# First version of a raw two-layer GNN kernel: sorted-edge segment max and mean through chunked runs, with hand-written semaphores across five engines

A Trainium2 kernel in raw Bass, reviewed for correctness before it was run.

## The reference

~~~python
import numpy as np
import jax
import jax.numpy as jnp
def _softmax(x, axis=-1):
    return jax.nn.softmax(x, axis=axis)
def _gelu(x):
    return jax.nn.gelu(x, approximate=True)
def _silu(x):
    return jax.nn.silu(x)
def _sigmoid(x):
    return jax.nn.sigmoid(x)
def _layernorm(x, axis=-1, eps=1e-05):
    m = jnp.mean(x, axis=axis, keepdims=True)
    v = jnp.var(x, axis=axis, keepdims=True)
    return (x - m) / jnp.sqrt(v + eps)
def _scatter_add(tgt, idx, src, axis=0):
    return tgt.at[idx].add(src)
def _segment_sum(src, seg, n):
    return jax.ops.segment_sum(src, seg, n)
kernel_name = 'mk_gnn_resnorm_d2_gnn_r32_619fd0'
def setup_inputs(seed: int=0):
    np.random.seed(seed)
    _w = jnp.asarray
    def _rec_inputs():
        import jax
        import jax.numpy as jnp
        _gk = jax.random.key(seed)
        x = -0.000202 + 1 * jax.random.normal(jax.random.fold_in(_gk, 1), (3125, 128), jnp.float32)
        src = jax.random.randint(jax.random.fold_in(_gk, 2), (100000,), 0, 3125, jnp.int32)
        dst = jax.random.randint(jax.random.fold_in(_gk, 3), (100000,), 0, 3125, jnp.int32)
        _o = jnp.argsort(dst, stable=True)
        src = src[_o]
        dst = dst[_o]
        edge_weight = jax.random.uniform(jax.random.fold_in(_gk, 13), (100000,), jnp.float32, 0.0, 1)
        return (x, src, dst, edge_weight)
    x, src, dst, edge_weight = _rec_inputs()
    def _L0_gnn_setup():
        import jax, jax.numpy as jnp
        import numpy as np
        N_NODES = 50000
        N_EDGES = 25000
        HID = 128
        key = jax.random.key(seed)
        ks = jax.random.split(key, 10)
        s_msg = 1.0 / np.sqrt(2 * HID + 1)
        s_u1 = 1.0 / np.sqrt(2 * HID)
        s_u2 = 1.0 / np.sqrt(HID)
        return {'z': jax.random.normal(ks[0], (N_NODES, HID), dtype=jnp.float32), 'edge_weight': jax.random.uniform(ks[1], (N_EDGES,), dtype=jnp.float32), 'edge_src': jax.random.randint(ks[2], (N_EDGES,), 0, N_NODES), 'edge_dst': jax.random.randint(ks[3], (N_EDGES,), 0, N_NODES), 'Wm': jax.random.normal(ks[4], (2 * HID + 1, HID), dtype=jnp.float32) * s_msg, 'bm': jax.random.normal(ks[5], (HID,), dtype=jnp.float32) * s_msg, 'W1': jax.random.normal(ks[6], (2 * HID, HID), dtype=jnp.float32) * s_u1, 'b1': jax.random.normal(ks[7], (HID,), dtype=jnp.float32) * s_u1, 'W2': jax.random.normal(ks[8], (HID, HID), dtype=jnp.float32) * s_u2, 'b2': jax.random.normal(ks[9], (HID,), dtype=jnp.float32) * s_u2}
    _L0_gnn_all = _L0_gnn_setup()
    _L0_gnn_in = {k: v for k, v in _L0_gnn_all.items() if k in ('Wm', 'bm', 'W1', 'b1', 'W2', 'b2')}
    del _L0_gnn_all
    def _L1_gnn_setup():
        import jax, jax.numpy as jnp
        import numpy as np
        N_NODES = 50000
        N_EDGES = 25000
        IN_CH, HID_CH, OUT_CH = (128, 256, 128)
        def _glorot(key, shape):
            fan_in, fan_out = (shape[1], shape[0])
            lim = float(np.sqrt(6.0 / (fan_in + fan_out)))
            return jax.random.uniform(key, shape, jnp.float32, -lim, lim)
        def _sage_conv(x, src, dst, Wl, bl, Wr, n_nodes):
            msg = x[src]
            agg = jax.ops.segment_sum(msg, dst, num_segments=n_nodes)
            deg = jax.ops.segment_sum(jnp.ones((src.shape[0],), x.dtype), dst, num_segments=n_nodes)
            mean = agg / jnp.maximum(deg, 1.0)[:, None]
            return mean @ Wl.T + bl + x @ Wr.T
        key = jax.random.key(seed)
        ks = jax.random.split(key, 8)
        x = jax.random.normal(ks[0], (N_NODES, IN_CH), jnp.float32)
        edge_index = jax.random.randint(ks[1], (2, N_EDGES), 0, N_NODES, jnp.int64)
        return {'x': x, 'edge_index': edge_index, 'W1l': _glorot(ks[2], (HID_CH, IN_CH)), 'b1l': jnp.zeros((HID_CH,), jnp.float32), 'W1r': _glorot(ks[3], (HID_CH, IN_CH)), 'W2l': _glorot(ks[4], (OUT_CH, HID_CH)), 'b2l': jnp.zeros((OUT_CH,), jnp.float32), 'W2r': _glorot(ks[5], (OUT_CH, HID_CH))}
    _L1_gnn_all = _L1_gnn_setup()
    _L1_gnn_in = {k: v for k, v in _L1_gnn_all.items() if k in ('W1l', 'b1l', 'W1r', 'W2l', 'b2l', 'W2r')}
    del _L1_gnn_all
    return {'x': x, 'src': src, 'dst': dst, 'edge_weight': edge_weight, 'L0_gnn_Wm': _L0_gnn_in['Wm'], 'L0_gnn_bm': _L0_gnn_in['bm'], 'L0_gnn_W1': _L0_gnn_in['W1'], 'L0_gnn_b1': _L0_gnn_in['b1'], 'L0_gnn_W2': _L0_gnn_in['W2'], 'L0_gnn_b2': _L0_gnn_in['b2'], 'L1_gnn_W1l': _L1_gnn_in['W1l'], 'L1_gnn_b1l': _L1_gnn_in['b1l'], 'L1_gnn_W1r': _L1_gnn_in['W1r'], 'L1_gnn_W2l': _L1_gnn_in['W2l'], 'L1_gnn_b2l': _L1_gnn_in['b2l'], 'L1_gnn_W2r': _L1_gnn_in['W2r']}
def reference(x, src, dst, edge_weight, L0_gnn_Wm, L0_gnn_bm, L0_gnn_W1, L0_gnn_b1, L0_gnn_W2, L0_gnn_b2, L1_gnn_W1l, L1_gnn_b1l, L1_gnn_W1r, L1_gnn_W2l, L1_gnn_b2l, L1_gnn_W2r):
    import jax
    import jax.numpy as jnp
    def _L0_gnn_ref(z, edge_weight, edge_src, edge_dst, Wm, bm, W1, b1, W2, b2):
        import jax, jax.numpy as jnp
        import numpy as np
        N_NODES = 50000
        N_EDGES = 25000
        HID = 128
        n, H = z.shape
        Wd, Ws, ww = (Wm[:H], Wm[H:2 * H], Wm[2 * H])
        msgs = z[edge_dst] @ Wd + z[edge_src] @ Ws + edge_weight[:, None] * ww[None, :] + bm
        agg = jax.ops.segment_max(msgs, edge_dst, num_segments=n)
        deg = jax.ops.segment_sum(jnp.ones_like(edge_weight), edge_dst, num_segments=n)
        agg = jnp.where(deg[:, None] > 0, agg, jnp.zeros((), dtype=z.dtype))
        W1a, W1b = (W1[:H], W1[H:])
        hidden = jax.nn.relu(z @ W1a + agg @ W1b + b1)
        return hidden @ W2 + b2
    def _L1_gnn_ref(x, edge_index, W1l, b1l, W1r, W2l, b2l, W2r):
        import jax, jax.numpy as jnp
        import numpy as np
        N_NODES = 50000
        N_EDGES = 25000
        IN_CH, HID_CH, OUT_CH = (128, 256, 128)
        def _glorot(key, shape):
            fan_in, fan_out = (shape[1], shape[0])
            lim = float(np.sqrt(6.0 / (fan_in + fan_out)))
            return jax.random.uniform(key, shape, jnp.float32, -lim, lim)
        def _sage_conv(x, src, dst, Wl, bl, Wr, n_nodes):
            msg = x[src]
            agg = jax.ops.segment_sum(msg, dst, num_segments=n_nodes)
            deg = jax.ops.segment_sum(jnp.ones((src.shape[0],), x.dtype), dst, num_segments=n_nodes)
            mean = agg / jnp.maximum(deg, 1.0)[:, None]
            return mean @ Wl.T + bl + x @ Wr.T
        src, dst = (edge_index[0], edge_index[1])
        n = x.shape[0]
        h = _sage_conv(x, src, dst, W1l, b1l, W1r, n)
        h = jax.nn.relu(h)
        out = _sage_conv(h, src, dst, W2l, b2l, W2r, n)
        return out
    edge_index = jnp.stack([src, dst])
    x = _layernorm(x + _L0_gnn_ref(x, edge_weight, src, dst, L0_gnn_Wm, L0_gnn_bm, L0_gnn_W1, L0_gnn_b1, L0_gnn_W2, L0_gnn_b2), axis=-1)
    x = _layernorm(x + _L1_gnn_ref(x, edge_index, L1_gnn_W1l, L1_gnn_b1l, L1_gnn_W1r, L1_gnn_W2l, L1_gnn_b2l, L1_gnn_W2r), axis=-1)
    return x
_drawn_inputs = setup_inputs
def setup_inputs(seed=0):
    import zlib
    import numpy as np
    out = dict(_drawn_inputs(seed))
    spreads = {'L1_gnn_b1l': (0.0, 0.1), 'L1_gnn_b2l': (0.0, 0.1)}
    factors = {'edge_weight': 8.0}
    for name, (base, spread) in spreads.items():
        noise = np.random.default_rng([zlib.crc32(name.encode()), seed]).standard_normal(out[name].shape)
        drawn = base * np.exp(spread * noise) if base else spread * noise
        out[name] = jnp.asarray(drawn.astype(out[name].dtype))
    for name, factor in factors.items():
        out[name] = (out[name] * factor).astype(out[name].dtype)
    return out
~~~

## The kernel

A first version; none has passed the check yet.

The kernel computes two residual GNN layers with layer norm over 3125 nodes and 100000 edges sorted by destination. Each partition takes a chunk of 784 consecutive edges. Three gather passes fetch source rows by indirect DMA, form running max or sum along the chunk, and dump the runs to DRAM. A scan over chunk ends supplies the carry for nodes that straddle chunks.
After each pass the node results are gathered back in groups of four tiles. The dense products, activations and normalisation then run as a skewed software pipeline over PE, ACT, DVE and the SP load and store queue. Linear parts are moved outside the max and the mean, so each edge needs only one gathered row per pass.

~~~python
import concourse.bass as bass
from concourse import mybir
from contextlib import ExitStack
P = 128
N = 3125
F = 128
HID2 = 256
E = 100000
NT = -(-N // P)
LASTN = N - (NT - 1) * P
BS = 7
NB = 4
RING = NB * BS
ROUNDS = -(-E // (P * RING))
CHUNK = ROUNDS * RING
FULL = E // CHUNK
TAIL = E - FULL * CHUNK
NODST = 4095.0
BIG = 1.7e38
ROWS = P * CHUNK
GROUPS = [(t, min(4, NT - t)) for t in range(0, NT, 4)]
NG = len(GROUPS)
EPS = 1e-5
def skewed(stages):
    for s in range(NG + max(o for o, _ in stages)):
        for off, stage in sorted(stages, key=lambda x: -x[0]):
            if 0 <= s - off < NG:
                stage(s - off)
def gnn_kernel(nc, x, src, dst, w, Wm, bm, W1, b1, W2, b2, W1lT, b1l, W1rT, W2lT, b2l, W2rT, out):
    f32, i32 = mybir.dt.float32, mybir.dt.int32
    ALU, ACT = mybir.AluOpType, mybir.ActivationFunctionType
    def dram(name, shape, dt=f32):
        return nc.dram_tensor(name, shape, dt, kind="Internal").ap()
    zs_d = dram("zs_d", [NT * P, F])
    x1_d = dram("x1_d", [NT * P, F])
    g_d = dram("g_d", [NT * P, F])
    r_d = dram("r_d", [NT * P, F])
    xT_d = dram("xT_d", [P, NT * P])
    x1T_d = dram("x1T_d", [P, NT * P])
    dst_d = dram("dst_d", [P, CHUNK])
    run_d = [dram(f"run_d{q}", [ROWS + P, F]) for q in range(3)]
    ctx = ExitStack()
    with ctx:
        def sb(name, shape, dt=f32):
            return ctx.enter_context(nc.sbuf_tensor(name, shape, dt))
        def sem(name):
            return ctx.enter_context(nc.semaphore(name))
        src_i = sb("src_i", [P, CHUNK], i32)
        dst_i = sb("dst_i", [P, CHUNK], i32)
        dst_f = sb("dst_f", [P, CHUNK])
        w_s = sb("w_s", [P, CHUNK])
        same = sb("same", [P, CHUNK])
        keep = sb("keep", [P, CHUNK])
        gath = sb("gath", [P, RING, F])
        runs = sb("runs", [P, RING, F])
        idx = sb("idx", [P, RING], i32)
        ident = sb("ident", [P, P])
        shift = sb("shift", [P, P])
        wrap = sb("wrap", [P, P])
        ones = sb("ones", [P, P])
        zero = sb("zero", [P, P])
        eps = sb("eps", [P, 1])
        node_i = sb("node_i", [P, NT], i32)
        node = sb("node", [P, NT])
        diag = sb("diag", [P, 2, P])
        ends = sb("ends", [P, 2, P])
        cont = sb("cont", [P, P])
        whole = sb("whole", [P, P])
        ma = sb("ma", [P, 2, P])
        mb = sb("mb", [P, 2, P])
        junk = sb("junk", [P, CHUNK])
        above = sb("above", [P, NT])
        above_i = sb("above_i", [P, NT], i32)
        cnt = sb("cnt", [P, NT])
        end = sb("end", [P, NT])
        begin = sb("begin", [P, NT])
        pend = sb("pend", [P, NT])
        tmp = sb("tmp", [P, 4, NT])
        has = sb("has", [P, NT])
        scale = sb("scale", [P, NT])
        idx_end = sb("idx_end", [P, NT], i32)
        idx_car = sb("idx_car", [P, NT], i32)
        carry = sb("carry", [P, 2, P])
        carry_n = sb("carry_n", [P, F])
        wm = sb("wm", [P, 2, F])
        ww = sb("ww", [P, F])
        rows = sb("rows", [1, 3, F])
        w1 = sb("w1", [P, 2, F])
        w2 = sb("w2", [P, F])
        cols = sb("cols", [P, 3])
        w1l = sb("w1l", [P, HID2])
        w1r = sb("w1r", [P, HID2])
        w2l = sb("w2l", [P, 2, F])
        w2r = sb("w2r", [P, 2, F])
        tT = sb("tT", [P, 2, 512])
        tN = sb("tN", [P, 2, 4, F])
        agg = sb("agg", [P, 2, 4, F])
        aggT = sb("aggT", [P, 2, 512])
        hidT = sb("hidT", [P, 2, 2, 512])
        yv = sb("yv", [P, 2, 4, F])
        yo = sb("yo", [P, 2, 4, F])
        yT = sb("yT", [P, 2, 512])
        st = sb("st", [P, 2, 4, 6])
        mv = sb("mv", [P, 2, 4, 2])
        sd = sb("sd", [P, 2, 4])
        rs = sb("rs", [P, 2, 4])
        bank = [ctx.enter_context(nc.psum_tensor(f"bank{i}", [P, 512], f32)) for i in range(8)]
        clean = sem("clean")
        l_src, l_dst, l_w, l_x, l_par = (sem(n) for n in ("l_src", "l_dst", "l_w", "l_x", "l_par"))
        consts = sem("consts")
        order = sem("order")
        dst_ready, dst_stored = sem("dst_ready"), sem("dst_stored")
        diag_ready, ends_ps, above_ready = sem("diag_ready"), sem("ends_ps"), sem("above_ready")
        chunk_in = [sem(f"chunk_in{i}") for i in range(4)]
        chunk_used = sem("chunk_used")
        end_ready, begin_ps, idx_ready, masks_ready = sem("end_ready"), sem("begin_ps"), sem("idx_ready"), sem("masks_ready")
        x_T, x_Ts, zs_ps, zs_sb = sem("x_T"), sem("x_Ts"), sem("zs_ps"), sem("zs_sb")
        xT_st = [sem(f"xT_st{i}") for i in range(2)]
        zs_st = [sem(f"zs_st{i}") for i in range(2)]
        filled = [sem(f"filled{q}") for q in range(3)]
        stepped = [sem(f"stepped{q}") for q in range(3)]
        landed = [[sem(f"landed{q}_{b}") for b in range(NB)] for q in range(3)]
        dumped = [[sem(f"dumped{q}_{b}") for b in range(NB)] for q in range(3)]
        last_T = [sem(f"last_T{q}") for q in range(3)]
        car_sc = [sem(f"car_sc{q}") for q in range(3)]
        car_T = [sem(f"car_T{q}") for q in range(3)]
        car_sb = [sem(f"car_sb{q}") for q in range(3)]
        car_st = [sem(f"car_st{q}") for q in range(3)]
        res_in = [[sem(f"res_in{q}_{i}") for i in range(2)] for q in range(3)]
        grp_in = [[sem(f"grp_in{q}_{i}") for i in range(2)] for q in range(3)]
        zd_ps = sem("zd_ps")
        agg_sb = [sem(f"agg_sb{q}") for q in range(3)]
        agg_T = [sem(f"agg_T{q}") for q in range(2)]
        agg_Ts = [sem(f"agg_Ts{q}") for q in range(2)]
        hid_ps = [sem(f"hid_ps{q}") for q in range(2)]
        hid_sb = [sem(f"hid_sb{q}") for q in range(2)]
        o_ps = [sem(f"o_ps{q}") for q in range(2)]
        var_sb = [sem(f"var_sb{q}") for q in range(3)]
        sd_sb = [sem(f"sd_sb{q}") for q in range(3)]
        y_sb = [sem(f"y_sb{q}") for q in range(3)]
        y_st = [[sem(f"y_st{q}_{i}") for i in range(2)] for q in range(3)]
        y_T, y_Ts = sem("y_T"), sem("y_Ts")
        yT_st = [sem(f"yT_st{i}") for i in range(2)]
        block = ctx.enter_context(nc.Block())
        def tiled(table, t, m):
            return table[t * P:(t + m) * P, :].rearrange("(t p) f -> p t f", p=P)
        def run_rows(q):
            return run_d[q][0:ROWS, :].rearrange("(p k) f -> p k f", k=CHUNK)
        runs_flat = runs[:, :, :].rearrange("p k f -> p (k f)")
        def chunk_buf(t):
            return runs_flat[:, (t % 4) * CHUNK:(t % 4 + 1) * CHUNK]
        @block.sync
        def _(sp):
            sp.wait_ge(clean, 4)
            for tile, table, s in ((dst_i, dst, l_dst), (src_i, src, l_src), (w_s, w, l_w)):
                sp.dma_start(tile[0:FULL, :], table[0:FULL * CHUNK].rearrange("(p k) -> p k", k=CHUNK)).then_inc(s, 16)
                sp.dma_start(tile[FULL:FULL + 1, 0:TAIL], table[FULL * CHUNK:E].rearrange("(p k) -> p k", p=1)).then_inc(s, 16)
            sp.dma_start(gath[:, 0:NT - 1, :], x[0:(NT - 1) * P, :].rearrange("(t p) f -> p t f", p=P)).then_inc(l_x, 16)
            sp.dma_start(gath[0:LASTN, NT - 1, :], x[(NT - 1) * P:N, :]).then_inc(l_x, 16)
            sp.wait_ge(dst_ready, 1)
            sp.dma_start(dst_d[:, :], dst_f[:, :]).then_inc(dst_stored, 16)
            for g, (t, m) in enumerate(GROUPS):
                sp.wait_ge(x_Ts, g + 1)
                sp.dma_start(xT_d[:, t * P:(t + m) * P], tT[:, g % 2, 0:m * P]).then_inc(xT_st[g % 2], 16)
                sp.wait_ge(zs_sb, g + 1)
                sp.dma_start(tiled(zs_d, t, m), yo[:, g % 2, 0:m, :]).then_inc(zs_st[g % 2], 16)
            def gather_pass(q):
                def turn(i):
                    for b in range(NB):
                        sp.wait_ge(stepped[q], i * RING + (b + 1) * BS)
                        sp.dma_start(run_rows(q)[:, bass.ds(i * RING + b * BS, BS), :],
                                     runs[:, b * BS:(b + 1) * BS, :]).then_inc(dumped[q][b], 16)
                with sp.Fori(0, ROUNDS) as i:
                    turn(i)
                sp.wait_ge(car_sb[q], 1)
                sp.dma_start(run_d[q][ROWS:ROWS + P, :], carry_n[:, :]).then_inc(car_st[q], 16)
            def load_group(q, tableT, table):
                def stage(g):
                    t, m = GROUPS[g]
                    if g >= 2:
                        sp.wait_ge(hid_ps[q], g - 1)
                        sp.wait_ge(var_sb[q], g - 1)
                    sp.dma_start(tT[:, g % 2, 0:m * P], tableT[:, t * P:(t + m) * P]).then_inc(grp_in[q][g % 2], 16)
                    if q == 0 and m + t == NT:
                        sp.dma_start(tN[0:LASTN, g % 2, 0, :], x[t * P:N, :]).then_inc(grp_in[q][g % 2], 16)
                    else:
                        sp.dma_start(tN[:, g % 2, 0:m, :], tiled(table, t, m)).then_inc(grp_in[q][g % 2], 16)
                return stage
            gather_pass(0)
            for i in range(2):
                sp.wait_ge(xT_st[i], 16 * len(range(i, NG, 2)))
                sp.wait_ge(zs_st[i], 16 * len(range(i, NG, 2)))
            def store_x1(g):
                t, m = GROUPS[g]
                sp.wait_ge(y_sb[0], g + 1)
                sp.dma_start(tiled(x1_d, t, m), yo[:, g % 2, 0:m, :]).then_inc(y_st[0][g % 2], 16)
            def store_x1T(g):
                t, m = GROUPS[g]
                sp.wait_ge(y_Ts, g + 1)
                sp.dma_start(x1T_d[:, t * P:(t + m) * P], yT[:, g % 2, 0:m * P]).then_inc(yT_st[g % 2], 16)
            skewed([(0, load_group(0, xT_d, x)), (4, store_x1), (5, store_x1T)])
            gather_pass(1)
            for i in range(2):
                sp.wait_ge(y_st[0][i], 16 * len(range(i, NG, 2)))
                sp.wait_ge(yT_st[i], 16 * len(range(i, NG, 2)))
            def store_gr(g):
                t, m = GROUPS[g]
                sp.wait_ge(y_sb[1], g + 1)
                sp.dma_start(tiled(g_d, t, m), yo[:, g % 2, 0:m, :]).then_inc(y_st[1][g % 2], 16)
                sp.dma_start(tiled(r_d, t, m), yv[:, g % 2, 0:m, :]).then_inc(y_st[1][g % 2], 16)
            skewed([(0, load_group(1, x1T_d, x1_d)), (4, store_gr)])
            gather_pass(2)
            for i in range(2):
                sp.wait_ge(y_st[1][i], 32 * len(range(i, NG, 2)))
            def load_r(g):
                t, m = GROUPS[g]
                if g >= 2:
                    sp.wait_ge(var_sb[2], g - 1)
                sp.dma_start(tN[:, g % 2, 0:m, :], tiled(r_d, t, m)).then_inc(grp_in[2][g % 2], 16)
            def store_out(g):
                t, m = GROUPS[g]
                sp.wait_ge(y_sb[2], g + 1)
                if t + m < NT:
                    sp.dma_start(tiled(out, t, m), yo[:, g % 2, 0:m, :]).then_inc(y_st[2][g % 2], 16)
                else:
                    sp.dma_start(out[t * P:N, :], yo[0:LASTN, g % 2, 0, :]).then_inc(y_st[2][g % 2], 16)
            skewed([(0, load_r), (2, store_out)])
            for i in range(2):
                sp.wait_ge(y_st[2][i], 16 * len(range(i, NG, 2)))
        @block.scalar
        def _(act):
            for tile, table in (
                (wm[:, :, :], Wm[0:2 * F, :].rearrange("(a p) f -> p a f", p=P)),
                (ww[:, :], Wm[2 * F:2 * F + 1, :].broadcast_to([P, F])),
                (rows[0:1, 0, :], bm.rearrange("(a f) -> a f", a=1)),
                (rows[0:1, 1, :], b2.rearrange("(a f) -> a f", a=1)),
                (rows[0:1, 2, :], b2l.rearrange("(a f) -> a f", a=1)),
                (w1[:, :, :], W1.rearrange("(a p) f -> p a f", p=P)),
                (w2[:, :], W2),
                (cols[:, 0:1], b1.rearrange("(p a) -> p a", a=1)),
                (cols[:, 1:2], b1l[0:P].rearrange("(p a) -> p a", a=1)),
                (cols[:, 2:3], b1l[P:2 * P].rearrange("(p a) -> p a", a=1)),
                (w1l[:, :], W1lT), (w1r[:, :], W1rT),
                (w2l[:, :, :], W2lT.rearrange("(a p) f -> p a f", p=P)),
                (w2r[:, :, :], W2rT.rearrange("(a p) f -> p a f", p=P)),
            ):
                act.dma_start(tile, table).then_inc(l_par, 16)
            for g, (t, m) in enumerate(GROUPS):
                act.wait_ge(x_T, g + 1)
                if g >= 2:
                    act.wait_ge(zs_ps, g - 1)
                    act.wait_ge(xT_st[g % 2], 16 * (g // 2))
                nc.scalar.copy(tT[:, g % 2, 0:m * P], bank[g % 2][:, 0:m * P]).then_inc(x_Ts, 1)
            def gather_pass(q):
                def turn(i, first):
                    for b in range(NB):
                        if not first:
                            act.wait_ge(stepped[q], (i - 1) * RING + (b + 1) * BS)
                        last = nc.scalar.copy(idx[:, b * BS:(b + 1) * BS], src_i[:, bass.ds(i * RING + b * BS, BS)])
                        if q == 0:
                            for j in range(BS):
                                last = nc.scalar.activation(gath[:, b * BS + j, :], ww[:, :], ACT.Copy,
                                                            scale=w_s[:, bass.ds(i * RING + b * BS + j, 1)])
                        last.then_inc(filled[q], 1)
                turn(0, True)
                with act.Fori(1, ROUNDS) as i:
                    turn(i, False)
            def root(q):
                def stage(g):
                    m = GROUPS[g][1]
                    act.wait_ge(var_sb[q], g + 1)
                    if g >= 2:
                        act.wait_ge(y_sb[q], g - 1)
                    nc.scalar.activation(sd[:, g % 2, 0:m], mv[:, g % 2, 0:m, 1], ACT.Sqrt,
                                         bias=eps[:, :]).then_inc(sd_sb[q], 1)
                return stage
            def copy_aggT(q):
                def stage(g):
                    m = GROUPS[g][1]
                    act.wait_ge(agg_T[q], g + 1)
                    if g >= 2:
                        act.wait_ge(hid_ps[q], g - 1)
                    nc.scalar.copy(aggT[:, g % 2, 0:m * P], bank[2][:, 0:m * P]).then_inc(agg_Ts[q], 1)
                return stage
            def relu(q, halves):
                def stage(g):
                    m = GROUPS[g][1]
                    act.wait_ge(hid_ps[q], g + 1)
                    if g >= 2:
                        act.wait_ge(o_ps[q], g - 1)
                    for a in range(halves):
                        last = nc.scalar.activation(hidT[:, g % 2, a, 0:m * P], bank[3 + a][:, 0:m * P], ACT.Relu,
                                                    bias=cols[:, q + a:q + a + 1])
                    last.then_inc(hid_sb[q], 1)
                return stage
            def copy_x1T(g):
                m = GROUPS[g][1]
                act.wait_ge(y_T, g + 1)
                if g >= 2:
                    act.wait_ge(yT_st[g % 2], 16 * (g // 2))
                nc.scalar.copy(yT[:, g % 2, 0:m * P], bank[7][:, 0:m * P]).then_inc(y_Ts, 1)
            act.wait_ge(l_par, 16 * 14)
            act.wait_ge(l_src, 32)
            act.wait_ge(l_w, 32)
            gather_pass(0)
            skewed([(1, copy_aggT(0)), (2, relu(0, 1)), (3, root(0)), (5, copy_x1T)])
            gather_pass(1)
            skewed([(1, copy_aggT(1)), (2, relu(1, 2))])
            gather_pass(2)
            skewed([(1, root(2))])
        @block.gpsimd
        def _(pool):
            nc.gpsimd.iota(node_i[:, :], pattern=[[P, NT]], base=0, channel_multiplier=1).then_inc(consts, 1)
            pool.wait_ge(clean, 5)
            nc.gpsimd.affine_select(out=ident[:, :], in_=ident[:, :], compare_op=ALU.not_equal, fill=1.0, base=0,
                                    pattern=[[-1, P]], channel_multiplier=1).then_inc(consts, 1)
            nc.gpsimd.affine_select(out=shift[:, :], in_=shift[:, :], compare_op=ALU.not_equal, fill=1.0, base=1,
                                    pattern=[[-1, P]], channel_multiplier=1).then_inc(consts, 1)
            nc.gpsimd.affine_select(out=wrap[:, :], in_=wrap[:, :], compare_op=ALU.not_equal, fill=1.0, base=P - 1,
                                    pattern=[[1, P]], channel_multiplier=-1).then_inc(consts, 1)
            pool.wait_ge(above_ready, 1)
            pool.wait_ge(dst_stored, 16)
            for t in range(NT):
                if t >= 4:
                    pool.wait_ge(chunk_used, t - 3)
                pool.indirect_dma_start(chunk_buf(t), None, dst_d[:, :],
                                        bass.IndirectOffsetOnAxis(ap=above_i[:, t:t + 1], axis=0)).then_inc(chunk_in[t % 4], 16)
            def gather_pass(q, table):
                def turn(i):
                    for b in range(NB):
                        pool.wait_ge(filled[q], i * NB + b + 1)
                        for j in range(b * BS, (b + 1) * BS):
                            pool.indirect_dma_start(gath[:, j, :], None, table,
                                                    bass.IndirectOffsetOnAxis(ap=idx[:, j:j + 1], axis=0),
                                                    compute_op=ALU.add if q == 0 else ALU.bypass).then_inc(landed[q][b], 16)
                with pool.Fori(0, ROUNDS) as i:
                    turn(i)
                for b in range(NB):
                    pool.wait_ge(dumped[q][b], 16 * ROUNDS)
                pool.wait_ge(idx_ready, 1)
                pool.wait_ge(stepped[q], CHUNK)
                pool.wait_ge(car_st[q], 16)
                for g, (t0, m) in enumerate(GROUPS):
                    for t in range(t0, t0 + m):
                        pool.indirect_dma_start(gath[:, t, :], None, run_d[q][:, :],
                                                bass.IndirectOffsetOnAxis(ap=idx_end[:, t:t + 1], axis=0)).then_inc(res_in[q][g % 2], 16)
                        pool.indirect_dma_start(runs[:, t, :], None, run_d[q][:, :],
                                                bass.IndirectOffsetOnAxis(ap=idx_car[:, t:t + 1], axis=0)).then_inc(res_in[q][g % 2], 16)
            for i in range(2):
                pool.wait_ge(zs_st[i], 16 * len(range(i, NG, 2)))
            gather_pass(0, zs_d[:, :])
            for i in range(2):
                pool.wait_ge(y_st[0][i], 16 * len(range(i, NG, 2)))
            gather_pass(1, x1_d[:, :])
            for i in range(2):
                pool.wait_ge(y_st[1][i], 32 * len(range(i, NG, 2)))
            gather_pass(2, g_d[:, :])
        @block.vector
        def _(dve):
            made = [0]
            def link(ins):
                made[0] += 1
                ins.then_inc(order, 1)
                dve.wait_ge(order, made[0])
            nc.vector.memset(dst_i[:, :], int(NODST)).then_inc(clean, 1)
            nc.vector.memset(src_i[:, :], 0).then_inc(clean, 1)
            nc.vector.memset(w_s[:, :], 0.0).then_inc(clean, 1)
            nc.vector.memset(gath[:, NT - 1, :], 0.0).then_inc(clean, 1)
            nc.vector.memset(ident[:, :], 0.0)
            nc.vector.memset(shift[:, :], 0.0)
            nc.vector.memset(wrap[:, :], 0.0).then_inc(clean, 1)
            nc.vector.memset(ones[:, :], 1.0)
            nc.vector.memset(zero[:, :], 0.0)
            nc.vector.memset(tN[:, :, :, :], 0.0)
            nc.vector.memset(same[:, 0:1], 0.0)
            nc.vector.memset(cont[:, 0:1], 0.0)
            nc.vector.memset(whole[:, 0:1], 0.0)
            link(nc.vector.memset(eps[:, :], EPS))
            dve.wait_ge(l_dst, 32)
            nc.vector.tensor_copy(dst_f[:, :], dst_i[:, :]).then_inc(dst_ready, 1)
            dve.wait_ge(dst_ready, 1)
            dve.wait_ge(consts, 4)
            nc.vector.tensor_scalar(diag[:, 0, :], ident[:, :], dst_f[:, 0:1], None, ALU.mult)
            nc.vector.tensor_scalar(diag[:, 1, :], ident[:, :], dst_f[:, CHUNK - 1:CHUNK], None, ALU.mult).then_inc(diag_ready, 1)
            nc.vector.tensor_copy(node[:, :], node_i[:, :])
            link(nc.vector.tensor_tensor(same[:, 1:CHUNK], dst_f[:, 1:CHUNK], dst_f[:, 0:CHUNK - 1], ALU.is_equal))
            link(nc.vector.tensor_scalar(keep[:, :], same[:, :], 2 * BIG, -BIG, ALU.mult, ALU.add))
            dve.wait_ge(ends_ps, 1)
            link(nc.vector.tensor_copy(ends[:, :, :], bank[4][:, 0:2 * P].rearrange("p (a c) -> p a c", a=2)))
            for t in range(NT):
                last = nc.vector.tensor_scalar(junk[:, 0:P], ends[:, 1, :], node[:, t:t + 1], None,
                                               ALU.is_le, ALU.add, accum_out=above[:, t:t + 1])
                link(last)
            nc.vector.tensor_copy(above_i[:, :], above[:, :]).then_inc(above_ready, 1)
            nc.vector.tensor_tensor(cont[:, 1:P], ends[:, 0, 1:P], ends[:, 1, 0:P - 1], ALU.is_equal)
            link(nc.vector.tensor_tensor(whole[:, 1:P], ends[:, 0, 0:P - 1], ends[:, 1, 0:P - 1], ALU.is_equal))
            nc.vector.tensor_copy(mb[:, 1, :], cont[:, :])
            link(nc.vector.tensor_tensor(ma[:, 1, :], cont[:, :], whole[:, :], ALU.mult))
            nc.vector.tensor_scalar(mb[:, 0, :], cont[:, :], 2 * BIG, -BIG, ALU.mult, ALU.add)
            link(nc.vector.tensor_scalar(ma[:, 0, :], ma[:, 1, :], 2 * BIG, -BIG, ALU.mult, ALU.add))
            for g, (t, m) in enumerate(GROUPS):
                dve.wait_ge(zs_ps, g + 1)
                if g >= 2:
                    dve.wait_ge(zs_st[g % 2], 16 * (g // 2))
                nc.vector.tensor_copy(yo[:, g % 2, 0:m, :],
                                      bank[2 + g % 2][:, 0:m * P].rearrange("p (t f) -> p t f", f=F)).then_inc(zs_sb, 1)
            for t in range(NT):
                dve.wait_ge(chunk_in[t % 4], 16 * (t // 4 + 1))
                nc.vector.tensor_scalar(junk[:, :], chunk_buf(t), node[:, t:t + 1], None, ALU.is_le, ALU.add,
                                        accum_out=cnt[:, t:t + 1]).then_inc(chunk_used, 1)
                dve.wait_ge(chunk_used, t + 1)
            nc.vector.tensor_scalar(tmp[:, 0, :], cnt[:, :], 0.0, None, ALU.is_equal)
            nc.vector.scalar_tensor_tensor(end[:, :], above[:, :], float(CHUNK), cnt[:, :], ALU.mult, ALU.add).then_inc(end_ready, 1)
            dve.wait_ge(end_ready, 1)
            nc.vector.tensor_scalar(tmp[:, 1, :], end[:, :], -1.0, 0.0, ALU.add, ALU.max)
            link(nc.vector.tensor_tensor(pend[:, :], above[:, :], tmp[:, 0, :], ALU.subtract))
            dve.wait_ge(begin_ps, 1)
            link(nc.vector.tensor_copy(begin[:, :], bank[4][:, 0:NT]))
            nc.vector.tensor_copy(idx_end[:, :], tmp[:, 1, :])
            link(nc.vector.tensor_tensor(tmp[:, 2, :], end[:, :], begin[:, :], ALU.subtract))
            nc.vector.tensor_scalar(has[:, :], tmp[:, 2, :], 0.0, None, ALU.is_gt)
            link(nc.vector.tensor_scalar(tmp[:, 3, :], tmp[:, 2, :], 1.0, None, ALU.max))
            link(nc.vector.reciprocal(tmp[:, 0, :], tmp[:, 3, :]))
            nc.vector.tensor_tensor(scale[:, :], tmp[:, 0, :], has[:, :], ALU.mult)
            link(nc.vector.scalar_tensor_tensor(tmp[:, 1, :], pend[:, :], float(CHUNK), begin[:, :], ALU.mult, ALU.is_gt))
            link(nc.vector.tensor_tensor(tmp[:, 2, :], tmp[:, 1, :], pend[:, :], ALU.mult))
            link(nc.vector.tensor_scalar(tmp[:, 3, :], tmp[:, 2, :], float(ROWS), None, ALU.add))
            nc.vector.tensor_copy(idx_car[:, :], tmp[:, 3, :]).then_inc(idx_ready, 1)
            def gather_pass(q):
                op0, op1 = (ALU.min, ALU.max) if q == 0 else (ALU.mult, ALU.add)
                mask = keep if q == 0 else same
                v = 0 if q == 0 else 1
                link(nc.vector.memset(runs[:, RING - 1, :], 0.0))
                def turn(i, first):
                    for b in range(NB):
                        dve.wait_ge(landed[q][b], 16 * BS * i + 16 * BS)
                        if not first:
                            dve.wait_ge(dumped[q][b], 16 * i)
                        for j in range(b * BS, (b + 1) * BS):
                            if not (first and j == 0):
                                dve.wait_ge(stepped[q], i * RING + j)
                            nc.vector.scalar_tensor_tensor(
                                runs[:, j, :], runs[:, (j - 1) % RING, :], mask[:, bass.ds(i * RING + j, 1)],
                                gath[:, j, :], op0, op1).then_inc(stepped[q], 1)
                turn(0, True)
                with dve.Fori(1, ROUNDS) as i:
                    turn(i, False)
                dve.wait_ge(last_T[q], 1)
                nc.vector.memset(carry[:, 0, 0:1], -BIG if q == 0 else 0.0)
                link(nc.vector.tensor_tensor(carry[:, 0, 1:P], bank[4][:, 0:P - 1], mb[:, v, 1:P], op0))
                nc.vector.tensor_tensor_scan(carry[:, 1, :], ma[:, v, :], carry[:, 0, :], 0.0, op0, op1).then_inc(car_sc[q], 1)
                dve.wait_ge(car_T[q], 1)
                nc.vector.tensor_copy(carry_n[:, :], bank[5][:, 0:F]).then_inc(car_sb[q], 1)
            def joined(q, g):
                dve.wait_ge(res_in[q][g % 2], 32 * sum(m for _, m in GROUPS[g % 2:g + 1:2]))
            def per_node(v, t, m):
                return v[:, t:t + m].unsqueeze(2).broadcast_to([P, m, F])
            def join0(g):
                t, m = GROUPS[g]
                joined(0, g)
                dve.wait_ge(zd_ps, g + 1)
                if g >= 2:
                    dve.wait_ge(agg_T[0], g - 1)
                a = agg[:, g % 2, 0:m, :]
                link(nc.vector.tensor_tensor(a, gath[:, t:t + m, :], runs[:, t:t + m, :], ALU.max))
                link(nc.vector.tensor_tensor(a, a, bank[g % 2][:, 0:m * P].rearrange("p (t f) -> p t f", f=F), ALU.add))
                nc.vector.tensor_tensor(a, a, per_node(has, t, m), ALU.mult).then_inc(agg_sb[0], 1)
            def stats(q, g):
                m = GROUPS[g][1]
                for j in range(m):
                    last = nc.vector.bn_stats(st[:, g % 2, j, :], yv[:, g % 2, j, :])
                link(last)
                for j in range(m):
                    last = nc.vector.bn_aggr(mv[:, g % 2, j, :], st[:, g % 2, j, :])
                last.then_inc(var_sb[q], 1)
            def residual0(g):
                m = GROUPS[g][1]
                dve.wait_ge(o_ps[0], g + 1)
                dve.wait_ge(grp_in[0][g % 2], 32 * (g // 2 + 1))
                if g >= 2:
                    dve.wait_ge(y_sb[0], g - 1)
                link(nc.vector.tensor_tensor(yv[:, g % 2, 0:m, :], bank[5 + g % 2][:, 0:m * P].rearrange("p (t f) -> p t f", f=F),
                                             tN[:, g % 2, 0:m, :], ALU.add))
                stats(0, g)
            def norm(q):
                def stage(g):
                    m = GROUPS[g][1]
                    dve.wait_ge(sd_sb[q], g + 1)
                    if g >= 2:
                        dve.wait_ge(y_st[q][g % 2], 16 * (g // 2))
                        if q == 0:
                            dve.wait_ge(y_T, g - 1)
                    link(nc.vector.reciprocal(rs[:, g % 2, 0:m], sd[:, g % 2, 0:m]))
                    for j in range(m):
                        last = nc.vector.tensor_scalar(yo[:, g % 2, j, :], yv[:, g % 2, j, :], mv[:, g % 2, j, 0:1],
                                                       rs[:, g % 2, j:j + 1], ALU.subtract, ALU.mult)
                    last.then_inc(y_sb[q], 1)
                return stage
            def join1(g):
                t, m = GROUPS[g]
                joined(1, g)
                if g >= 2:
                    dve.wait_ge(agg_T[1], g - 1)
                a = agg[:, g % 2, 0:m, :]
                link(nc.vector.tensor_tensor(a, gath[:, t:t + m, :], runs[:, t:t + m, :], ALU.add))
                nc.vector.tensor_tensor(a, a, per_node(scale, t, m), ALU.mult).then_inc(agg_sb[1], 1)
            def take1(g):
                m = GROUPS[g][1]
                dve.wait_ge(o_ps[1], g + 1)
                dve.wait_ge(grp_in[1][g % 2], 32 * (g // 2 + 1))
                if g >= 2:
                    dve.wait_ge(y_st[1][g % 2], 32 * (g // 2))
                nc.vector.tensor_copy(yo[:, g % 2, 0:m, :], bank[5][:, 0:m * P].rearrange("p (t f) -> p t f", f=F))
                nc.vector.tensor_tensor(yv[:, g % 2, 0:m, :], bank[6][:, 0:m * P].rearrange("p (t f) -> p t f", f=F),
                                        tN[:, g % 2, 0:m, :], ALU.add).then_inc(y_sb[1], 1)
                dve.wait_ge(y_sb[1], g + 1)
                nc.vector.memset(st[:, g % 2, 0, 0:1], 0.0).then_inc(var_sb[1], 1)
            def join2(g):
                t, m = GROUPS[g]
                joined(2, g)
                dve.wait_ge(grp_in[2][g % 2], 16 * (g // 2 + 1))
                if g >= 2:
                    dve.wait_ge(y_sb[2], g - 1)
                link(nc.vector.tensor_tensor(agg[:, g % 2, 0:m, :], gath[:, t:t + m, :], runs[:, t:t + m, :], ALU.add))
                for j in range(m):
                    last = nc.vector.scalar_tensor_tensor(yv[:, g % 2, j, :], agg[:, g % 2, j, :], scale[:, t + j:t + j + 1],
                                                          tN[:, g % 2, j, :], ALU.mult, ALU.add)
                link(last)
                stats(2, g)
            gather_pass(0)
            skewed([(1, join0), (3, residual0), (4, norm(0))])
            gather_pass(1)
            skewed([(1, join1), (3, take1)])
            gather_pass(2)
            skewed([(1, join2), (2, norm(2))])
        @block.tensor
        def _(pe):
            pe.wait_ge(diag_ready, 1)
            for a in range(2):
                last = nc.tensor.matmul(bank[4][:, a * P:(a + 1) * P], ones[:, :], diag[:, a, :], start=True, stop=True)
            last.then_inc(ends_ps, 1)
            pe.wait_ge(l_x, 32)
            pe.wait_ge(l_par, 16 * 14)
            for g in range(NG + 1):
                if g < NG:
                    t, m = GROUPS[g]
                    if g >= 2:
                        pe.wait_ge(x_Ts, g - 1)
                    for j in range(m):
                        last = nc.tensor.transpose(bank[g % 2][:, j * P:(j + 1) * P], gath[:, t + j, :], ident[:, :])
                    last.then_inc(x_T, 1)
                if g:
                    h, (t, m) = g - 1, GROUPS[g - 1]
                    pe.wait_ge(x_Ts, h + 1)
                    if h >= 2:
                        pe.wait_ge(zs_sb, h - 1)
                    for j in range(m):
                        last = nc.tensor.matmul(bank[2 + h % 2][:, j * P:(j + 1) * P], tT[:, h % 2, j * P:(j + 1) * P],
                                                wm[:, 1, :], start=True, stop=True)
                    last.then_inc(zs_ps, 1)
            pe.wait_ge(end_ready, 1)
            nc.tensor.matmul(bank[4][:, 0:NT], shift[:, :], end[:, :], start=True, stop=False)
            nc.tensor.matmul(bank[4][:, 1:NT], wrap[:, :], end[:, 0:NT - 1], start=False, stop=True).then_inc(begin_ps, 1)
            def carries(q):
                pe.wait_ge(stepped[q], CHUNK)
                nc.tensor.transpose(bank[4][:, 0:P], runs[:, RING - 1, :], ident[:, :]).then_inc(last_T[q], 1)
                pe.wait_ge(car_sc[q], 1)
                nc.tensor.transpose(bank[5][:, 0:P], carry[:, 1, :], ident[:, :]).then_inc(car_T[q], 1)
            def product_zd(g):
                m = GROUPS[g][1]
                pe.wait_ge(grp_in[0][g % 2], 32 * (g // 2 + 1))
                if g >= 2:
                    pe.wait_ge(agg_sb[0], g - 1)
                for j in range(m):
                    o = bank[g % 2][:, j * P:(j + 1) * P]
                    nc.tensor.matmul(o, tT[:, g % 2, j * P:(j + 1) * P], wm[:, 0, :], start=True, stop=False)
                    last = nc.tensor.matmul(o, ones[0:1, :], rows[0:1, 0, :], start=False, stop=True)
                last.then_inc(zd_ps, 1)
            def agg_transposed(q):
                def stage(g):
                    m = GROUPS[g][1]
                    pe.wait_ge(agg_sb[q], g + 1)
                    if g >= 1:
                        pe.wait_ge(agg_Ts[q], g)
                    for j in range(m):
                        last = nc.tensor.transpose(bank[2][:, j * P:(j + 1) * P], agg[:, g % 2, j, :], ident[:, :])
                    last.then_inc(agg_T[q], 1)
                return stage
            def hidden(q, wa, wb, halves):
                def stage(g):
                    m = GROUPS[g][1]
                    pe.wait_ge(agg_Ts[q], g + 1)
                    pe.wait_ge(grp_in[q][g % 2], 32 * (g // 2 + 1))
                    if g >= 1:
                        pe.wait_ge(hid_sb[q], g)
                    for a in range(halves):
                        o = bank[3 + a][:, 0:m * P]
                        nc.tensor.matmul(o, wa[:, a * P:(a + 1) * P], tT[:, g % 2, 0:m * P], start=True, stop=False)
                        last = nc.tensor.matmul(o, wb[:, a * P:(a + 1) * P], aggT[:, g % 2, 0:m * P], start=False, stop=True)
                    last.then_inc(hid_ps[q], 1)
                return stage
            def out0(g):
                m = GROUPS[g][1]
                pe.wait_ge(hid_sb[0], g + 1)
                if g >= 2:
                    pe.wait_ge(var_sb[0], g - 1)
                for j in range(m):
                    o = bank[5 + g % 2][:, j * P:(j + 1) * P]
                    nc.tensor.matmul(o, hidT[:, g % 2, 0, j * P:(j + 1) * P], w2[:, :], start=True, stop=False)
                    last = nc.tensor.matmul(o, ones[0:1, :], rows[0:1, 1, :], start=False, stop=True)
                last.then_inc(o_ps[0], 1)
            def x1_transposed(g):
                m = GROUPS[g][1]
                pe.wait_ge(y_sb[0], g + 1)
                if g >= 1:
                    pe.wait_ge(y_Ts, g)
                for j in range(m):
                    last = nc.tensor.transpose(bank[7][:, j * P:(j + 1) * P], yo[:, g % 2, j, :], ident[:, :])
                last.then_inc(y_T, 1)
            def out1(g):
                m = GROUPS[g][1]
                pe.wait_ge(hid_sb[1], g + 1)
                if g >= 1:
                    pe.wait_ge(y_sb[1], g)
                for j in range(m):
                    for o, wt in ((bank[5][:, j * P:(j + 1) * P], w2l), (bank[6][:, j * P:(j + 1) * P], w2r)):
                        for a in range(2):
                            last = nc.tensor.matmul(o, hidT[:, g % 2, a, j * P:(j + 1) * P], wt[:, a, :],
                                                    start=a == 0, stop=a == 1 and wt is w2l)
                        if wt is w2r:
                            last = nc.tensor.matmul(o, ones[0:1, :], rows[0:1, 2, :], start=False, stop=True)
                last.then_inc(o_ps[1], 1)
            carries(0)
            w1f = w1[:, :, :].rearrange("p a f -> p (a f)")
            skewed([(0, product_zd), (1, agg_transposed(0)), (2, hidden(0, w1f[:, 0:F], w1f[:, F:2 * F], 1)),
                    (3, out0), (5, x1_transposed)])
            carries(1)
            skewed([(1, agg_transposed(1)), (2, hidden(1, w1r, w1l, 2)), (3, out1)])
            carries(2)
_INS = ["x", "src", "dst", "edge_weight", "L0_gnn_Wm", "L0_gnn_bm", "L0_gnn_W1", "L0_gnn_b1", "L0_gnn_W2", "L0_gnn_b2",
        "L1_gnn_W1l", "L1_gnn_b1l", "L1_gnn_W1r", "L1_gnn_W2l", "L1_gnn_b2l", "L1_gnn_W2r"]
_TRANSPOSED = ["L1_gnn_W1l", "L1_gnn_W1r", "L1_gnn_W2l", "L1_gnn_W2r"]
def kernel(**inputs):
    import numpy as np
    import concourse.bacc as bacc
    from concourse import mybir as _mybir
    from concourse.bass_utils import run_bass_kernel_spmd as run
    nc = bacc.Bacc("TRN2", target_bir_lowering=False, num_devices=1)
    arrays, args = {}, []
    for name in _INS:
        a = np.asarray(inputs[name])
        a = np.ascontiguousarray(a.T if name in _TRANSPOSED else a)
        arrays[f"in_{name}_dram"] = a
        args.append(nc.dram_tensor(f"in_{name}_dram", a.shape, _mybir.dt.from_np(a.dtype), kind="ExternalInput").ap())
    args.append(nc.dram_tensor("out_0_dram", (N, F), _mybir.dt.float32, kind="ExternalOutput").ap())
    gnn_kernel(nc, *args)
    r = run(nc, [arrays], core_ids=[0])
    return r.results[0]["out_0_dram"]
~~~

## The check

The check is the build for the chip, then a run in the instruction-level simulator with its race detector on. The run must end, and the outputs must be finite and agree with the reference within bounds. The ways it can end:

A. it passes
B. a data race: two accesses to the same memory (SBUF, PSUM or DRAM) that nothing orders, a PSUM bank conflict among them
C. a semaphore race: a wait that different increments can meet, or an increment or clear that is not ordered with a wait and can change what the wait sees
D. deadlock or hang: instructions wait on each other for ever, whether the build finds the cycle, the simulator stops, or the run times out
E. NaN or inf turns up in an output or on the way
F. wrong values: finite, but they differ from the reference by more than the check allows
G. a read of memory that was never written or still holds another tile's data, or an access out of bounds
H. the build refuses the kernel: no space, an operand or instruction that the hardware rules do not allow, or a check of the builder such as low-precision accumulation
I. the chip stops the program with an error

## The review, before the run

Constants: NT = 25, LASTN = 53, CHUNK = 784, FULL = 127, TAIL = 432, NG = 7 with a last group of one tile. About 120 semaphores are used. SBUF is far from full.

**Order of the pass 0 pipeline (least trusted).** `skewed` emits the stages of step s from the highest offset down.
- PE runs `[(0, product_zd), (1, agg_transposed(0)), (2, hidden), (3, out0), (5, x1_transposed)]`. At s=2 it issues `hidden(0)`, `agg_transposed(1)`, `product_zd(2)`. `out0(0)` comes only at s=3.
- `product_zd(2)` waits `grp_in[0][0]` >= 32 * (2 // 2 + 1) = 64. `load_group` for g=0 supplies 32, so the other 32 must come from g=2.
- SP's `load_group` for g=2 first runs `sp.wait_ge(hid_ps[q], g - 1)` and `sp.wait_ge(var_sb[q], g - 1)`. Both precede both DMAs, the `tT` load included.
- `hid_ps[0]` >= 1 is met by `hidden(0)`. `var_sb[0]` >= 1 needs `stats(0, 0)` inside `residual0(0)`, which waits `o_ps[0]` >= 1.
- `o_ps[0]` is incremented only by `out0(0)`, which stands behind `product_zd(2)` in PE's in-order stream.

The cycle is PE `product_zd(2)` → SP load of group 2 → DVE `residual0(0)` → PE `out0(0)`. Two buffers of `tT`/`tN` cannot cover a product at offset 0 and a residual at offset 3. No other increment of `var_sb[0]` or `grp_in[0][0]` exists. Pass 1 escapes: its first reader of `grp_in[1]` is `hidden` at offset 2, so `out1(0)` at s=3 precedes `hidden(2)` at s=4.

**`res_in` (second suspicion).** Pool issues all 50 result gathers with no wait between groups. Groups 0, 2, 4 and 6 share `res_in[q][0]`. `joined(0, 0)` waits for 128, and group 2's increments are not ordered after that wait. The Trainium skill's page "DMA: Bandwidth & Descriptors" warns that in-flight DMAs sharing a semaphore can fill an intermediate count early. A strict detector could report this before the stall. When the wait passes, group 2 may not have been issued, because group 1's eight gathers come first.

**Other semaphores, closed.**
- `landed`: 7 × 16 per trip. The next trip's DMAs need `filled`, which follows `stepped`.
- `dumped`: DVE waits 16*i before overwriting block b, so one dump is in flight per block.
- `chunk_in`: four slots, guarded by `chunk_used` >= t-3.
- `xT_st`, `zs_st`, `y_st`, `yT_st`: each group's stores are issued after those of the previous group of its parity were waited for.

**PSUM.** Banks 0 and 1 (`agg_sb`), 2 (`agg_Ts`), 3 and 4 (`hid_sb`), 5 and 6 (`var_sb` or `y_sb`) and 7 (`y_Ts`) are each rewritten only after the reader signals. Every `start=True` in a shared bank follows a finished group.

**DVE read-after-write.** Dependent steps use `link`, a wait on their own `dst_ready`, `stepped`, `chunk_used` or `end_ready`, or in `norm` the wait on `sd_sb`.

**Reuse of `gath` and `runs`.** ACT starts filling `gath` after the last `x_T`. Result gathers follow all `dumped`, `stepped` >= 784 and `car_st`.

**Indices.** Padding destination 4095 keeps `above` <= 127. `shift` and `wrap` give begin[n] = end[n-1]. Empty nodes give finite rows and `has` = 0. `idx_car` falls back to row ROWS, whose carry is neutral.

**Numerics.** 2*BIG = 3.4e38 is finite. The min/max mask and the scan select correctly. Layer norm uses population variance with eps under the root. Padded rows stay finite, since the last tile of `gath` was zeroed and `tN` still holds group 4's rows there.

**Build.** Run-time offsets, `accum_out` and column 0 of the `begin` product without `stop` carry some risk. Nothing is plainly refused.

Chances: A 2%, B 4%, C 30%, D 53%, E 1%, F 2%, G 2%, H 5%, I 1%.
Forecast: D.

## The result

The version failed with a semaphore race.

~~~text
SemaphoreRace: DVE (I-2338) waits for semaphore $175 res_in0_0 >= 128, which can be met by Pool (I-1138) (incremented it to 16), Pool (I-1141) (incremented it to 32), Pool (I-1144) (incremented it to 48), Pool (I-1147) (incremented it to 64), Pool (I-1150) (incremented it to 80), Pool (I-1153) (incremented it to 96), Pool (I-1156) (incremented it to 112), Pool (I-1159) (incremented it to 128) and also by Pool (I-1156) (incremented it to 112), Pool (I-1159) (incremented it to 128), Pool (I-1186) (incremented it to 144), Pool (I-1189) (incremented it to 160), Pool (I-1192) (incremented it to 176), Pool (I-1195) (incremented it to 192), Pool (I-1198) (incremented it to 208), Pool (I-1201) (incremented it to 224): on hardware the wait may pass after either.
~~~

## The repair

A later version passed the same check. Against the failing version:

~~~diff
--- before.py
+++ after.py
@@ -20,6 +20,7 @@
 ROWS = P * CHUNK
 GROUPS = [(t, min(4, NT - t)) for t in range(0, NT, 4)]
 NG = len(GROUPS)
+GB = 4
 EPS = 1e-5
 def skewed(stages):
     for s in range(NG + max(o for o, _ in stages)):
@@ -92,8 +93,8 @@
         w1r = sb("w1r", [P, HID2])
         w2l = sb("w2l", [P, 2, F])
         w2r = sb("w2r", [P, 2, F])
-        tT = sb("tT", [P, 2, 512])
-        tN = sb("tN", [P, 2, 4, F])
+        tT = sb("tT", [P, GB, 512])
+        tN = sb("tN", [P, GB, 4, F])
         agg = sb("agg", [P, 2, 4, F])
         aggT = sb("aggT", [P, 2, 512])
         hidT = sb("hidT", [P, 2, 2, 512])
@@ -126,8 +127,8 @@
         car_T = [sem(f"car_T{q}") for q in range(3)]
         car_sb = [sem(f"car_sb{q}") for q in range(3)]
         car_st = [sem(f"car_st{q}") for q in range(3)]
-        res_in = [[sem(f"res_in{q}_{i}") for i in range(2)] for q in range(3)]
-        grp_in = [[sem(f"grp_in{q}_{i}") for i in range(2)] for q in range(3)]
+        res_in = [sem(f"res_in_{g}") for g in range(NG)]
+        grp_in = [[sem(f"grp_in{q}_{i}") for i in range(GB)] for q in range(3)]
         zd_ps = sem("zd_ps")
         agg_sb = [sem(f"agg_sb{q}") for q in range(3)]
         agg_T = [sem(f"agg_T{q}") for q in range(2)]
@@ -177,14 +178,14 @@
             def load_group(q, tableT, table):
                 def stage(g):
                     t, m = GROUPS[g]
-                    if g >= 2:
-                        sp.wait_ge(hid_ps[q], g - 1)
-                        sp.wait_ge(var_sb[q], g - 1)
-                    sp.dma_start(tT[:, g % 2, 0:m * P], tableT[:, t * P:(t + m) * P]).then_inc(grp_in[q][g % 2], 16)
+                    if g >= GB:
+                        sp.wait_ge(hid_ps[q], g - GB + 1)
+                        sp.wait_ge(var_sb[q], g - GB + 1)
+                    sp.dma_start(tT[:, g % GB, 0:m * P], tableT[:, t * P:(t + m) * P]).then_inc(grp_in[q][g % GB], 16)
                     if q == 0 and m + t == NT:
-                        sp.dma_start(tN[0:LASTN, g % 2, 0, :], x[t * P:N, :]).then_inc(grp_in[q][g % 2], 16)
+                        sp.dma_start(tN[0:LASTN, g % GB, 0, :], x[t * P:N, :]).then_inc(grp_in[q][g % GB], 16)
                     else:
-                        sp.dma_start(tN[:, g % 2, 0:m, :], tiled(table, t, m)).then_inc(grp_in[q][g % 2], 16)
+                        sp.dma_start(tN[:, g % GB, 0:m, :], tiled(table, t, m)).then_inc(grp_in[q][g % GB], 16)
                 return stage
             gather_pass(0)
             for i in range(2):
@@ -214,9 +215,9 @@
                 sp.wait_ge(y_st[1][i], 32 * len(range(i, NG, 2)))
             def load_r(g):
                 t, m = GROUPS[g]
-                if g >= 2:
-                    sp.wait_ge(var_sb[2], g - 1)
-                sp.dma_start(tN[:, g % 2, 0:m, :], tiled(r_d, t, m)).then_inc(grp_in[2][g % 2], 16)
+                if g >= GB:
+                    sp.wait_ge(var_sb[2], g - GB + 1)
+                sp.dma_start(tN[:, g % GB, 0:m, :], tiled(r_d, t, m)).then_inc(grp_in[2][g % GB], 16)
             def store_out(g):
                 t, m = GROUPS[g]
                 sp.wait_ge(y_sb[2], g + 1)
@@ -329,6 +330,7 @@
                 def turn(i):
                     for b in range(NB):
                         pool.wait_ge(filled[q], i * NB + b + 1)
+                        pool.wait_ge(filled[q], 1)
                         for j in range(b * BS, (b + 1) * BS):
                             pool.indirect_dma_start(gath[:, j, :], None, table,
                                                     bass.IndirectOffsetOnAxis(ap=idx[:, j:j + 1], axis=0),
@@ -343,9 +345,9 @@
                 for g, (t0, m) in enumerate(GROUPS):
                     for t in range(t0, t0 + m):
                         pool.indirect_dma_start(gath[:, t, :], None, run_d[q][:, :],
-                                                bass.IndirectOffsetOnAxis(ap=idx_end[:, t:t + 1], axis=0)).then_inc(res_in[q][g % 2], 16)
+                                                bass.IndirectOffsetOnAxis(ap=idx_end[:, t:t + 1], axis=0)).then_inc(res_in[g], 16)
                         pool.indirect_dma_start(runs[:, t, :], None, run_d[q][:, :],
-                                                bass.IndirectOffsetOnAxis(ap=idx_car[:, t:t + 1], axis=0)).then_inc(res_in[q][g % 2], 16)
+                                                bass.IndirectOffsetOnAxis(ap=idx_car[:, t:t + 1], axis=0)).then_inc(res_in[g], 16)
             for i in range(2):
                 pool.wait_ge(zs_st[i], 16 * len(range(i, NG, 2)))
             gather_pass(0, zs_d[:, :])
@@ -452,7 +454,7 @@
                 dve.wait_ge(car_T[q], 1)
                 nc.vector.tensor_copy(carry_n[:, :], bank[5][:, 0:F]).then_inc(car_sb[q], 1)
             def joined(q, g):
-                dve.wait_ge(res_in[q][g % 2], 32 * sum(m for _, m in GROUPS[g % 2:g + 1:2]))
+                dve.wait_ge(res_in[g], 32 * GROUPS[g][1] * (q + 1))
             def per_node(v, t, m):
                 return v[:, t:t + m].unsqueeze(2).broadcast_to([P, m, F])
             def join0(g):
@@ -476,11 +478,11 @@
             def residual0(g):
                 m = GROUPS[g][1]
                 dve.wait_ge(o_ps[0], g + 1)
-                dve.wait_ge(grp_in[0][g % 2], 32 * (g // 2 + 1))
+                dve.wait_ge(grp_in[0][g % GB], 32 * (g // GB + 1))
                 if g >= 2:
                     dve.wait_ge(y_sb[0], g - 1)
                 link(nc.vector.tensor_tensor(yv[:, g % 2, 0:m, :], bank[5 + g % 2][:, 0:m * P].rearrange("p (t f) -> p t f", f=F),
-                                             tN[:, g % 2, 0:m, :], ALU.add))
+                                             tN[:, g % GB, 0:m, :], ALU.add))
                 stats(0, g)
             def norm(q):
                 def stage(g):
@@ -507,24 +509,24 @@
             def take1(g):
                 m = GROUPS[g][1]
                 dve.wait_ge(o_ps[1], g + 1)
-                dve.wait_ge(grp_in[1][g % 2], 32 * (g // 2 + 1))
+                dve.wait_ge(grp_in[1][g % GB], 32 * (g // GB + 1))
                 if g >= 2:
                     dve.wait_ge(y_st[1][g % 2], 32 * (g // 2))
                 nc.vector.tensor_copy(yo[:, g % 2, 0:m, :], bank[5][:, 0:m * P].rearrange("p (t f) -> p t f", f=F))
                 nc.vector.tensor_tensor(yv[:, g % 2, 0:m, :], bank[6][:, 0:m * P].rearrange("p (t f) -> p t f", f=F),
-                                        tN[:, g % 2, 0:m, :], ALU.add).then_inc(y_sb[1], 1)
+                                        tN[:, g % GB, 0:m, :], ALU.add).then_inc(y_sb[1], 1)
                 dve.wait_ge(y_sb[1], g + 1)
                 nc.vector.memset(st[:, g % 2, 0, 0:1], 0.0).then_inc(var_sb[1], 1)
             def join2(g):
                 t, m = GROUPS[g]
                 joined(2, g)
-                dve.wait_ge(grp_in[2][g % 2], 16 * (g // 2 + 1))
+                dve.wait_ge(grp_in[2][g % GB], 16 * (g // GB + 1))
                 if g >= 2:
                     dve.wait_ge(y_sb[2], g - 1)
                 link(nc.vector.tensor_tensor(agg[:, g % 2, 0:m, :], gath[:, t:t + m, :], runs[:, t:t + m, :], ALU.add))
                 for j in range(m):
                     last = nc.vector.scalar_tensor_tensor(yv[:, g % 2, j, :], agg[:, g % 2, j, :], scale[:, t + j:t + j + 1],
-                                                          tN[:, g % 2, j, :], ALU.mult, ALU.add)
+                                                          tN[:, g % GB, j, :], ALU.mult, ALU.add)
                 link(last)
                 stats(2, g)
             gather_pass(0)
@@ -568,12 +570,12 @@
                 nc.tensor.transpose(bank[5][:, 0:P], carry[:, 1, :], ident[:, :]).then_inc(car_T[q], 1)
             def product_zd(g):
                 m = GROUPS[g][1]
-                pe.wait_ge(grp_in[0][g % 2], 32 * (g // 2 + 1))
+                pe.wait_ge(grp_in[0][g % GB], 32 * (g // GB + 1))
                 if g >= 2:
                     pe.wait_ge(agg_sb[0], g - 1)
                 for j in range(m):
                     o = bank[g % 2][:, j * P:(j + 1) * P]
-                    nc.tensor.matmul(o, tT[:, g % 2, j * P:(j + 1) * P], wm[:, 0, :], start=True, stop=False)
+                    nc.tensor.matmul(o, tT[:, g % GB, j * P:(j + 1) * P], wm[:, 0, :], start=True, stop=False)
                     last = nc.tensor.matmul(o, ones[0:1, :], rows[0:1, 0, :], start=False, stop=True)
                 last.then_inc(zd_ps, 1)
             def agg_transposed(q):
@@ -590,12 +592,12 @@
                 def stage(g):
                     m = GROUPS[g][1]
                     pe.wait_ge(agg_Ts[q], g + 1)
-                    pe.wait_ge(grp_in[q][g % 2], 32 * (g // 2 + 1))
+                    pe.wait_ge(grp_in[q][g % GB], 32 * (g // GB + 1))
                     if g >= 1:
                         pe.wait_ge(hid_sb[q], g)
                     for a in range(halves):
                         o = bank[3 + a][:, 0:m * P]
-                        nc.tensor.matmul(o, wa[:, a * P:(a + 1) * P], tT[:, g % 2, 0:m * P], start=True, stop=False)
+                        nc.tensor.matmul(o, wa[:, a * P:(a + 1) * P], tT[:, g % GB, 0:m * P], start=True, stop=False)
                         last = nc.tensor.matmul(o, wb[:, a * P:(a + 1) * P], aggT[:, g % 2, 0:m * P], start=False, stop=True)
                     last.then_inc(hid_ps[q], 1)
                 return stage
~~~

## Which parts matter

Each of these was run through the same check:

- the repair without its part at lines 180 to 332 (from `if g >= 2:`) of the failing version: deadlocked ("DeadlockException: Deadlock detected! / simulate(): machine quiescent with 7 timeline(s) still parked — deadlock: /   core 0 I-1287: parked on SemWait { wait: SyncWait { sync_type: semaphore, id: 217, ant_name: Some("y_st0_0"), wait_mode: sem_ge_imm, wait_value: Some(64), wait_reg: None }, receive_overhead_ns: 8 }")
- the repair without its part at lines 483 to 515 (from `tN[:, g % 2, 0:m, :], ALU.add))`) of the failing version: deadlocked ("DeadlockException: Deadlock detected! / simulate(): machine quiescent with 5 timeline(s) still parked — deadlock: /   core 0 I-1549: parked on SemWait { wait: SyncWait { sync_type: semaphore, id: 219, ant_name: Some("y_st1_0"), wait_mode: sem_ge_imm, wait_value: Some(128), wait_reg: None }, receive_overhead_ns: 8 }")
- the repair without its part at lines 521 to 571 (from `dve.wait_ge(grp_in[2][g % 2], 16 * (g // 2 + 1))`) of the failing version: deadlocked ("DeadlockException: Deadlock detected! / simulate(): machine quiescent with 7 timeline(s) still parked — deadlock: /   core 0 I-1281: parked on SemWait { wait: SyncWait { sync_type: semaphore, id: 217, ant_name: Some("y_st0_0"), wait_mode: sem_ge_imm, wait_value: Some(64), wait_reg: None }, receive_overhead_ns: 8 }")
- the repair without its part at lines 576 to 598 (from `nc.tensor.matmul(o, tT[:, g % 2, j * P:(j + 1) * P], wm[:, 0, :], star`) of the failing version: deadlocked ("DeadlockException: Deadlock detected! / simulate(): machine quiescent with 5 timeline(s) still parked — deadlock: /   core 0 I-1281: parked on SemWait { wait: SyncWait { sync_type: semaphore, id: 217, ant_name: Some("y_st0_0"), wait_mode: sem_ge_imm, wait_value: Some(64), wait_reg: None }, receive_overhead_ns: 8 }")

## Why

**The fault.** Pool's result gathers put alternate groups on one semaphore and never wait between groups. After `pool.wait_ge(car_st[q], 16)`, the loop over `GROUPS` issues two indirect DMAs per tile. Each ends in `.then_inc(res_in[q][g % 2], 16)`, and nothing in that loop waits on DVE.

Groups 0, 2, 4 and 6 therefore all add to `res_in0_0`. DVE reads it through `dve.wait_ge(res_in[q][g % 2], 32 * sum(m for _, m in GROUPS[g % 2:g + 1:2]))`. For q = 0 and g = 0 the threshold is 32 * 4 = 128, so the tool's wait is the one in `join0(0)`.

**The message, counted.**
- Group 0 has four tiles and two gathers each: the eight increments I-1138 to I-1159, 16 to 128.
- Eight more gathers, in the same steps of three numbers, fit before I-1186. They are group 1's and go to `res_in0_1`.
- I-1186 to I-1201 are then the first six gathers of group 2, taking the count from 144 to 224.

The tool's second set is I-1156, I-1159 and those six. That is also eight times 16, or 128, while the first six gathers of group 0 are missing. Those six fill tiles 0 to 2 of `gath` and `runs`, which `join0(0)` reads next. Since no wait holds group 2 back until `joined(0, 0)` has passed, or until group 0's increments have landed, both sets are legal.

**What removes it.** `res_in = [sem(f"res_in_{g}") for g in range(NG)]`, the two `.then_inc(res_in[g], 16)` lines, and `dve.wait_ge(res_in[g], 32 * GROUPS[g][1] * (q + 1))`. Each group now has its own counter, and one pass adds exactly 32 * m to it. A threshold of 32 * m * (q + 1) can be met only by all gathers of that group so far.

Sharing the counter over passes is safe. Pool waits for every store of pass q on `y_st[q]` before it starts pass q + 1. Those stores follow `y_sb[q]`, and in DVE's code that follows the group's join. This is a cure, not a silenced check.

**The rest of the repair.** `GB = 4`, the deeper `tT` and `tN`, the four `grp_in` slots and the later load guards do nothing for this race. They address a second fault found by reading. In PE's code `product_zd(2)` (step 2) stands before `out0(0)` (step 3). `product_zd(2)` waits for the load of group 2, and SP holds that load on `var_sb[0]` >= 1. DVE gives this only after `o_ps[0]`, that is, after `out0(0)`.

The four runs without parts all deadlocked, but each mixes two-slot and four-slot indexing. Without the part at lines 483 to 515, for example, `take1(4)` asks `grp_in[1][0]` for 96, while groups 0 and 4 supply only 64. These runs show that the pieces must change together. They do not show the failing version's own cycle. The `res_in` change alone, with two slots, was not run.

**Not settled.** No run isolates `pool.wait_ge(filled[q], 1)`. The wait above it already asks for at least 1, so it changes no count, and why it is there is not shown. Passes 1 and 2 had the same `res_in` pattern, but the message names only pass 0.

## On a chip

The race could do harm: the Trainium skill's page "DMA: Bandwidth & Descriptors" says DMAs in flight on one semaphore can meet a count with later completions while an earlier one has not fully landed, and reports stale reads from this on trn2. Here `join0(0)` could then combine old bytes of `gath` and `runs`, giving wrong values in `agg` without an error of its own. By the reading of the second fault above, this version would then also stall in pass 0, so those values would show in an output only once the cycle is mended. This rests on that page and the code; no chip run is shown.

## The review in hindsight

The review named the cause and chose another letter. Under `res_in` it wrote that "Groups 0, 2, 4 and 6 share `res_in[q][0]`" and that group 2's increments "are not ordered after that wait", found the threshold of 128, gave C 30% and forecast D.

The step that went wrong is "When the wait passes, group 2 may not have been issued, because group 1's eight gathers come first." It weighed likely timing where only ordering counts. Eight gathers in between are no wait, and Pool's loop has none. Its own two sentences, that Pool issues the gathers "with no wait between groups" and that group 2's increments are not ordered after the wait, were together already enough for a semaphore race.

It did say that a strict detector "could report this before the stall", but it did not place the two faults on DVE's timeline. `skewed([(1, join0), (3, residual0), (4, norm(0))])` puts `join0(0)` at step 1. `residual0(0)`, where DVE enters the cycle, comes at step 3. The racy wait stands ahead of the stall, and the cycle does not stop Pool from issuing group 2. That favoured the race as the first failure.

The review's deadlock trace agrees with the code, and the repair widens exactly those buffers. The failing version's own deadlock was not run.

## What to carry to other kernels

When several DMAs add to one semaphore, list every increment that may be in flight at each wait and ask whether a different subset reaches the threshold. For such DMAs, check that the wait needs every increment that may be in flight, or that the later ones are issued only after this wait, or another wait for the same increments, has passed; work issued in between is not an order. Where DMA semaphores are indexed by `g % 2`, check that each wait takes the total, or that the issuer waits for the consumer or for the earlier increments before it uses the same parity again; otherwise add such a wait or give each group its own, and check any reuse of that one over passes in the same way. When two faults are found, place both in program order before deciding which shows first.
